# A change to a kernel

A Trainium2 kernel in raw Bass. Each change is traced through the code before it is run; then its result is given, and at the end why.

## The inputs

From the reference program:

~~~python
kernel_name = 'mk_prb_d1_jaxref_r8_6b6292'
~~~

The reference program's inputs, by name, type and shape:

~~~text
L0_attn_x: float32 [1, 1024, 256]
L0_attn_Wq: float32 [256, 2048]
L0_attn_Wk: float32 [256, 2048]
L0_attn_Wv: float32 [256, 2048]
L0_attn_Wproj: float32 [2048, 256]
L0_attn_q_rms_w: float32 [128]
L0_attn_k_rms_w: float32 [128]
L0_attn_subln_w: float32 [128]
L0_ffn_weight: float8_e4m3fn [256, 256]
L0_ffn_weight_scale: float32 []
L0_ffn_input_scale: bfloat16 []
~~~

## The kernel

This version passes the check below. Parts that the changes do not touch are left out, as marked.

~~~python
import numpy as np
import concourse.bass as bass
from concourse import mybir
from contextlib import ExitStack
def build_block(nc, x, wq, wk, wv, wproj, q_w, k_w, sub_w, ffn_w, ffn_ws, ffn_xs, out):
    f32, f32r, bf16 = mybir.dt.float32, mybir.dt.float32r, mybir.dt.bfloat16
    i32, u8 = mybir.dt.int32, mybir.dt.uint8
    ALU, ACT, AX = mybir.AluOpType, mybir.ActivationFunctionType, mybir.AxisListType
    P = 128
    T, C = x.shape[0], x.shape[1]
    D = q_w.shape[0]
    H = wq.shape[1] // D
    NT = T // P
    KT = C // P
    NPAIR = NT // 2
    EPS = 1e-5
    SCALE = float(D) ** -0.5
    BIG = 1e30
    E4M3_MAX = 448.0
    ORDER = [7, 0, 6, 1, 5, 2, 4, 3]
    GROUPS = [sorted(ORDER[:4], reverse=True), sorted(ORDER[4:], reverse=True)]
    RANK = {i: (g, GROUPS[g].index(i)) for g in range(2) for i in GROUPS[g]}
    CHUNKS = [[(j, min(j + 4, i + 1)) for j in range(0, i + 1, 4)] for i in ORDER]
    CHUNK0 = [sum(len(c) for c in CHUNKS[:s]) for s in range(NT + 1)]
    CPH = CHUNK0[NT]
    MISC = ["proj0a", "proj0b", "qkT0", "qkT1", "qkT2", "qkT3", "proj1a", "proj1b"]
    JOB_BANK = {"proj0b": "yT", "qkT0": "yT", "qkT2": "qkv", "proj1a": "qkv"}
    TAIL_BANK = {"proj0a": "small", "proj0b": None, "proj1a": "qkv", "proj1b": "big1"}
    MISC_FIRST = [m for m in MISC if m.startswith("qkT")]
    MISC_LAST = [m for m in MISC if not m.startswith("qkT")]
    MISC_TAIL = ["proj0a", "proj0b", "proj1a", "proj1b"]
    def misc_done(h, job):
        if isinstance(h, int) and h < 0:
            return int(job[3]) + 1
        if isinstance(h, int) and h == 0:
            return NPAIR + MISC_FIRST.index(job) + 1
        base = NPAIR + len(MISC_FIRST) + (h - 1) * len(MISC)
        if isinstance(h, int) and h == H - 1:
            return base + MISC_LAST.index(job) + 1
        if isinstance(h, int) and h == H:
            return base - len(MISC) + len(MISC_LAST) + MISC_TAIL.index(job) + 1
        return base + MISC.index(job) + 1
    def past(eng, sem, count):
        if not isinstance(count, int) or count > 0:
            eng.wait_ge(sem, count)
    ctx = ExitStack()
    with ctx:
        def sb(name, shape, dt=f32):
            return ctx.enter_context(nc.sbuf_tensor(name, shape, dt))
        def pb(name, shape, dt=f32):
            return ctx.enter_context(nc.psum_tensor(name, shape, dt))
        def sem(name):
            return ctx.enter_context(nc.semaphore(name))
# ... lines 54 to 80 left out
        neg_max = sb("neg_max", [P, 2, NT])
        row_sum = sb("row_sum", [P, 2, 2, 4])
        pT_hi = [sb(f"pT_hi{g}", [P, GROUPS[g][0] + 1, 4 * P], f32r) for g in range(2)]
        pT_lo = [sb(f"pT_lo{g}", [P, GROUPS[g][0] + 1, 4 * P], f32r) for g in range(2)]
        yT_hi = sb("yT_hi", [P, 2, 4 * P], f32r)
        yT_lo = sb("yT_lo", [P, 2, 4 * P], f32r)
        y_sq = sb("y_sq", [P, 2, 4 * P])
        y_blocks = sb("y_blocks", [P, 4 * P])
        y_part = sb("y_part", [P, 16])
        y_pair = sb("y_pair", [P, 4, 2, 4], f32r)
        y_pick = sb("y_pick", [P, 4, 9])
        quarters = sb("quarters", [P, P], f32r)
        quarter_row = sb("quarter_row", [P, 32])
        in_quarter = sb("in_quarter", [P, 2, 4])
        y_ms = sb("y_ms", [P, 2, 4])
        y_r = sb("y_r", [P, 2, 4])
        q_col = sb("q_col", [P, 4])
        stats = sb("stats", [P, NT, 6])
        mean_var = sb("mean_var", [P, NT, 2])
        rstd = sb("rstd", [P, NT])
        xs_b = sb("xs_b", [P, 1], bf16)
        ffn_s = sb("ffn_s", [P, 4])
# ... lines 103 to 108 left out
        score_big = pb("score_big", [P, 1024])
# ... lines 110 to 112 left out
        qkv_ps = pb("qkv_ps", [P, 512])
# ... lines 114 to 158 left out
        scores_masked = sem("scores_masked")
# ... lines 160 to 165 left out
        y_squared = sem("y_squared")
# ... lines 167 to 171 left out
        y_crossed = sem("y_crossed")
        y_picked = sem("y_picked")
        quarter_made = sem("quarter_made")
        y_meaned = sem("y_meaned")
        el2_ready = sem("el2_ready")
        y_normed = sem("y_normed")
        proj_ready = sem("proj_ready")
        misc_read = sem("misc_read")
# ... lines 180 to 187 left out
        def over_heads(eng, body):
            body(0, 0, None, 0)
            body(1, 1, 0, 1)
            with eng.Fori(1, H // 2 - 1) as pair:
                body(pair * 2, 0, pair, None)
                body(pair * 2 + 1, 1, None, pair + 1)
            body(H - 2, 0, NT - 1, None)
            body(H - 1, 1, None, None)
        def scale_qk(eng, h, k):
            eng.tensor_tensor(
                qk_n[:, k % 2], stage_of(h, k)[:, :, 0:2 * D].rearrange("p t (a d) -> p t a d", d=D),
                qk_r[:, k % 2, :].rearrange("p (t a) -> p t a", a=2).unsqueeze(3).broadcast_to([P, 2, 2, D]),
                ALU.mult).then_inc(qk_normed, 1)
        w8T_ps = misc[:, :].bitcast(bf16)
        WARM_UP = 24
        KEEP_WARM = 10
        def qkv_bank(h, k):
            return yT_ps if isinstance(h, int) and k % 2 and (h == 0 or h == 1 and k <= 5) else qkv_ps
        def xT_bank(n):
            return (pT_ps[0][:, :], pT_ps[1][:, :], misc[:, :], score_small[:, :])[n]
        def first_ps(k):
            return (misc[:, :], score_small[:, :], score_big[:, 0:4 * P], score_big[:, 4 * P:8 * P])[k]
        def stage_of(h, k):
            if isinstance(h, int) and h == 0 and k >= 2:
                room = bias[:, 1, :] if k == 2 else probs[:, 1, :]
                return room[:, 0:6 * D].rearrange("p (t n) -> p t n", t=2)
            return stage[:, k % 2]
        def squares_of(h, k):
            if isinstance(h, int) and h == 0 and k % 2:
                return y_sq[:, 0, :].rearrange("p (t n) -> p t n", t=2)
            return squares[:, :, :]
        def bank_of(h, job):
            if isinstance(h, int) and h == H:
                return TAIL_BANK[job]
            return JOB_BANK.get(job)
        def job_ps(h, job):
            return {"yT": yT_ps[:, :], "qkv": qkv_ps[:, :], "small": score_small[:, :], "big0": score_big[:, 0:4 * P],
                    "big1": score_big[:, 4 * P:8 * P]}.get(bank_of(h, job), misc[:, :])
        def sum_ps(h, g):
            if is_last(h):
                return score_big[:, 0:32] if g else qkv_ps[:, 0:32]
            return misc[:, 0:32]
        def bias_xn(t):
            return bias[:, t // 4, (t % 4) * C:(t % 4 + 1) * C]
        def is_last(h):
            return isinstance(h, int) and h == H - 1
        def score_at(i):
            w = (i + 1) * P
            if i < 4:
                return score_small, 0, [(0, w)]
            if w == 640:
                return score_big, 128, [(0, 384), (384, 640)]
            return score_big, 0, [(0, 512), (512, w)]
        @block.sync
        def _(sp):
            for n in range(4):
                quarter = slice(n * NT // 4, (n + 1) * NT // 4)
                sp.dma_start(acc[:, quarter, :], x_v[:, quarter, :]).then_inc(x_loaded[n], 16)
            def load_w(h, par):
                for n, w in enumerate((wq_v, wk_v, wv_v)):
                    sp.dma_start(w_raw[:, par, :, n * D:(n + 1) * D], w[:, :, h, :]).then_inc(w_loaded[par], 16)
            def load_wp(h, par):
                sp.dma_start(wp_raw[:, par, :], wp_v[:, h, :]).then_inc(wp_loaded[par], 16)
            load_w(0, 0)
            load_w(1, 1)
            load_wp(0, 0)
            def head(h, par, tile, after):
                if not (isinstance(h, int) and h + 2 >= H):
                    sp.wait_ge(w_split, h + 1)
                    load_w(h + 2, par)
                if not is_last(h):
                    past(sp, wp_split, h)
                    load_wp(h + 1, 1 - par)
            over_heads(sp, head)
            for g in range(2):
                for n, i in enumerate(GROUPS[g]):
                    if n % 2 == 0:
                        sp.wait_ge(misc_read, misc_done(H, f"proj{g}{'ab'[n // 2]}"))
                    sp.dma_start(out_v[:, i, :], acc[:, i, :]).then_inc(stored, 16)
            sp.wait_ge(stored, 16 * NT)
        @block.gpsimd
        def _(pool):
            steps = [0]
            def link(ins):
                steps[0] += 1
                ins.then_inc(pool_step, 1)
                pool.wait_ge(pool_step, steps[0])
            def then_x(ins, t, step):
                ins.then_inc(x_stepped, 1)
                pool.wait_ge(x_stepped, t * 3 + step)
                pool.nop(nofuse=True)
            pool.memset(minus_half[:, :], -0.5)
            link(pool.memset(ident[:, :], 0.0))
            pool.affine_select(out=ident[:, :], in_=ident[:, :], compare_op=ALU.not_equal, fill=1.0, base=0,
                               pattern=[[-1, P]], channel_multiplier=1).then_inc(const_ready, 1)
            pool.wait_ge(const_ready, 1)
            pool.tensor_copy(ident_b[:, :], ident[:, :]).then_inc(const_ready, 1)
            for h in range(H):
                pool.memset(slopes[:, h:h + 1], float(np.float32(2.0 ** (-0.5 * (h + 1)))))
            link(pool.iota(dist[:, :], pattern=[[-1, T]], base=T - P, channel_multiplier=1,
                           allow_small_or_imprecise_dtypes=True))
            pool.affine_select(out=dist[:, :], in_=dist[:, :], compare_op=ALU.is_ge, fill=BIG, base=T - P,
                               pattern=[[-1, T]], channel_multiplier=1).then_inc(const_ready, 1)
# ... lines 291 to 294 left out
            def split_w(h, par):
                pool.wait_ge(w_loaded[par], 48 * (h // 2 + 1) if isinstance(h, int) else (h - par) * 24 + 48)
                past(pool, qkv_ready, (h - 1) * NT)
                pool.nop(nofuse=True)
# ... lines 299 to 302 left out
            def split_wp(h, par):
                pool.wait_ge(wp_loaded[par], 16 * (h // 2 + 1) if isinstance(h, int) else (h - par) * 8 + 16)
                past(pool, proj_ready, (h - 1) * 4)
                pool.nop(nofuse=True)
                pool.tensor_scalar(wp_raw[:, par], wp_raw[:, par], q_col[:, 3:4], None,
                                   ALU.mult).then_inc(wp_scaled, 1)
                pool.wait_ge(wp_scaled, h + 1)
                pool.nop(nofuse=True)
# ... lines 311 to 335 left out
            def clip_x(t):
                tokens = slice(t * P, (t + 1) * P) if isinstance(t, int) else bass.ds(t * P, P)
                flat = x_u[:, :].rearrange("p (k t) -> p k t", t=P)
                then_x(pool.tensor_tensor(flat, xT_hi[:, :, tokens].bitcast(f32), xT_lo[:, :, tokens].bitcast(f32), ALU.add), t, 1)
                then_x(pool.tensor_scalar(x_u[:, :], x_u[:, :], ffn_s[:, 1:2], 1.0, ALU.mult, ALU.mult), t, 2)
                pool.tensor_scalar(x_u[:, :], x_u[:, :], E4M3_MAX, -E4M3_MAX, ALU.min, ALU.max).then_inc(x_clipped, 1)
# ... lines 342 to 348 left out
            def norm_y(h, g):
                pool.wait_ge(y_meaned, 2 * h + g + 1)
                pool.tensor_tensor(y_r[:, g, :], y_ms[:, g, :], minus_half[:, 0:4], ALU.pow).then_inc(y_normed, 1)
            def split_y(h, g):
                pool.wait_ge(y_summed, 2 * h + g + 1)
                past(pool, y_crossed, 2 * h + g)
                pool.nop(nofuse=True)
                part = y_part[:, :].rearrange("p (r c) -> p r c", c=4)
                pool.tensor_copy(y_pair[:, :, 0, :], part).then_inc(y_part_hi, 1)
                pool.wait_ge(y_part_hi, 2 * h + g + 1)
                pool.nop(nofuse=True)
                pool.tensor_tensor(y_pair[:, :, 1, :], part, y_pair[:, :, 0, :].bitcast(f32),
                                   ALU.subtract).then_inc(y_paired, 1)
# ... lines 362 to 372 left out
            pool.wait_ge(xT_read, 2 * KT)
            def head(h, par, tile, after):
                first, last = isinstance(h, int) and h == 0, is_last(h)
                if tile is not None:
                    round_x(tile)
                if not first:
                    split_y(h - 1, 0)
                if not (isinstance(h, int) and h + 2 >= H):
                    split_w(h + 2, par)
                if not first:
                    norm_y(h - 1, 0)
                if not last:
                    for k in range(NPAIR - 1):
                        split_v(h + 1, 1 - par, k)
                        norm_qk(h + 1, k)
                        if k == 0 and not first:
                            split_y(h - 1, 1)
                    split_v(h + 1, 1 - par, NPAIR - 1)
                    norm_qk(h + 1, NPAIR - 1)
                else:
                    split_y(h - 1, 1)
                if not first:
                    norm_y(h - 1, 1)
                split_wp(h, par)
                if after is not None:
                    if first:
                        pool.wait_ge(ffn_scaled, 1)
                    clip_x(after)
            over_heads(pool, head)
            split_y(H - 1, 0)
            norm_y(H - 1, 0)
            split_y(H - 1, 1)
            norm_y(H - 1, 1)
        @block.tensor
        def _(pe):
            def product(dst, a_hi, a_lo, b_hi, b_lo, start=True, stop=True):
                pe.matmul(dst, a_hi, b_hi, start=start, stop=False)
                pe.matmul(dst, a_hi, b_lo, start=False, stop=False)
                return pe.matmul(dst, a_lo, b_hi, start=False, stop=stop)
            def bank_free(h, job):
                if isinstance(h, int) and h < 0:
                    return
                tail = isinstance(h, int) and h == H
                jobs = MISC_TAIL if tail else MISC_LAST if is_last(h) else MISC
                if isinstance(h, int) and h == 0:
                    jobs = MISC_FIRST
                bank = bank_of(h, job)
                if tail and bank in ("small", "big0", "big1"):
                    pe.wait_ge(scores_masked, NT * H)
                    return
                same = [m for m in jobs[:jobs.index(job)] if bank_of(h, m) == bank]
                if job == "proj0a" and not tail:
                    pe.wait_ge(y_picked, 2 * h - 1)
                if job == "qkT1" or tail and bank == "qkv":
                    past(pe, y_picked, 2 * h - 1 if tail else 2 * h)
                if same:
                    pe.wait_ge(misc_read, misc_done(h, same[-1]))
                elif bank == "qkv":
                    pe.wait_ge(qkv_read, NT * (min(h + 2, H) if isinstance(h, int) else h + 2))
                elif bank == "yT" and isinstance(h, int) and h == 0:
                    pe.wait_ge(qkv_read, NT + 6)
                elif bank == "yT":
                    pe.wait_ge(y_split, 2 * h)
                else:
                    before = "qkT3" if isinstance(h, int) and h <= 1 else "proj1b"
                    pe.wait_ge(misc_read, misc_done(h - 1, before))
            def project(h, par, k):
                if k == 0:
                    pe.wait_ge(w_split, h + 1)
                past(pe, qkv_read, NT * h + k - (1 if isinstance(h, int) and (h == 0 or h == 1 and 1 <= k <= 6) else 0))
                if k == 0 and not (isinstance(h, int) and h <= 1):
                    pe.wait_ge(misc_read, misc_done(h - 2, "proj1a" if not (isinstance(h, int) and h == 2) else "qkT2"))
                for kt in range(KT):
                    at = (slice(None), kt, slice(k * P, (k + 1) * P))
                    last = product(qkv_bank(h, k)[:, 0:3 * D], xT_hi[at], xT_lo[at], w_hi[:, par, kt], w_lo[:, par, kt],
                                   start=kt == 0, stop=kt == KT - 1)
                last.then_inc(qkv_ready, 1)
# ... lines 450 to 458 left out
            def score(h, par, s):
                i, n = ORDER[s], NT * h + s
                if s == 0:
                    pe.wait_ge(misc_read, misc_done(h - 1, "qkT3"))
                past(pe, scores_masked, n - 1)
                ps, at, parts = score_at(i)
# ... lines 465 to 478 left out
            def attend(h, par, g, half):
                nj = GROUPS[g][0] + 1
                weight = [sum(i >= j for i in GROUPS[g]) for j in range(nj)]
                cut = next(j for j in range(nj + 1) if 2 * sum(weight[:j]) >= sum(weight))
                if half == 0:
                    pe.wait_ge(pT_split, CPH * h + CHUNK0[4 * (g + 1)])
                    pe.wait_ge(v_split, NPAIR * (h + 1))
                    past(pe, y_split, 2 * h + g)
                    if g == 0:
                        pe.wait_ge(misc_read, misc_done(h, "proj0b" if is_last(h) else "qkT0"))
                for j in range(0, cut) if half == 0 else range(cut, nj):
                    w = weight[j] * P
                    last = product(yT_ps[:, 0:w], v_hi[:, par, j, :], v_lo[:, par, j, :],
                                   pT_hi[g][:, j, 0:w], pT_lo[g][:, j, 0:w], start=j == 0, stop=j == nj - 1)
                if half == 1:
                    last.then_inc(yT_ready, 1)
            def sum_y(h, g):
                pe.wait_ge(y_paired, 2 * h + g + 1)
                past(pe, y_picked, 2 * h + g)
                if is_last(h) and g == 0:
                    pe.wait_ge(misc_read, misc_done(h, "proj1a"))
                elif is_last(h):
                    pe.wait_ge(scores_masked, NT * H)
                elif g == 0:
                    pe.wait_ge(misc_read, misc_done(h, "qkT3" if isinstance(h, int) and h == 0 else "proj1b"))
                else:
                    pe.wait_ge(misc_read, misc_done(h + 1, "proj0a"))
                if isinstance(h, int) and (h, g) == (0, 0):
                    pe.wait_ge(w8T_read, 1)
                pe.matmul(sum_ps(h, g), quarters[:, :], y_pair[:, :, :, :].rearrange("p r l c -> p (r l c)"),
                          start=True, stop=True).then_inc(y_crossed, 1)
            def project_out(h, par, g, half, now):
                bank_free(now, f"proj{g}{'ab'[half]}")
                if isinstance(now, int) and now == 1 and (g, half) == (0, 0):
                    pe.wait_ge(w8T_read, 1)
                if half == 0:
                    pe.wait_ge(y_split, 2 * h + g + 1)
                    pe.wait_ge(wp_split, h + 1)
                for r in (2 * half, 2 * half + 1):
                    at = (slice(None), g, slice(r * P, (r + 1) * P))
                    last = product(job_ps(h + 1, f"proj{g}{'ab'[half]}")[:, (r % 2) * C:(r % 2 + 1) * C], yT_hi[at], yT_lo[at],
                                   wp_hi[:, par], wp_lo[:, par])
                last.then_inc(proj_ready, 1)
            pe.wait_ge(const_ready, 2)
            def warm(count):
                for _ in range(count):
                    pe.matmul(score_big[:, 0:4 * P], ident_b[:, :], ident_b[:, :].unsqueeze(1).broadcast_to([P, 4, P]),
                              start=True, stop=True)
            warm(WARM_UP)
            def transpose_x(n):
                half, kt = n // KT, n % KT
                pe.wait_ge(xn_ready, 4 * half + 4)
                for t in range(4):
                    last = pe.transpose(xT_bank(n)[:, t * P:(t + 1) * P],
                                        bias_xn(4 * half + t)[:, kt * P:(kt + 1) * P], ident[:, :])
                last.then_inc(xT_ready, 1)
# ... lines 535 to 553 left out
            def transpose_w8():
                pe.wait_ge(wb_ready, 1)
                pe.wait_ge(misc_read, misc_done(0, "qkT3"))
                for o in range(KT):
                    for i in range(KT):
# ... lines 559 to 561 left out
            def ffn(h, t):
                pe.wait_ge(xq_ready, t + 1)
                pe.wait_ge(y_split, 2 * h)
                for kt in range(KT):
                    last = pe.matmul(yT_ps[:, 0:C], xqT[:, kt, :], w8T[:, kt, :], start=kt == 0, stop=kt == KT - 1)
                last.then_inc(ffn_ready, 1)
            def head(h, par, tile, after):
                first, last = isinstance(h, int) and h == 0, is_last(h)
                for s in range(NT):
                    if s == 2 and not last and not first:
                        project(h + 1, 1 - par, 2)
                    if s < NT - 1:
                        score(h, par, s + 1)
                    elif not last:
                        score(h + 1, 1 - par, 0)
                    if s == 0:
                        if not last and not first:
                            project(h + 1, 1 - par, 0)
                        if not first:
                            attend(h - 1, 1 - par, 1, 0)
                    if s == 1:
                        if not first:
                            sum_y(h - 1, 0)
                        if not last and not first:
                            project(h + 1, 1 - par, 1)
                        if not first:
                            attend(h - 1, 1 - par, 1, 1)
                    if s == 3 and tile is not None:
                        ffn(h, tile)
                    if s in (2, 3, 4):
                        if not last and s > 2:
                            project(h + 1, 1 - par, 2 * s - 2)
                        if s == 4 and not last:
                            transpose_qk(h + 1, 1 - par, 0, h)
                            transpose_qk(h + 1, 1 - par, 1, h)
                        if s < 4 and not first:
                            if s == 3 and tile is not None:
                                pe.wait_ge(ffn_added, tile + 1)
                            if s == 3:
                                sum_y(h - 1, 1)
                            project_out(h - 1, 1 - par, 0, s - 2, h)
                        if not last:
                            project(h + 1, 1 - par, 2 * s - 1)
                    if s == 5:
                        attend(h, par, 0, 0)
                        if not last:
                            transpose_qk(h + 1, 1 - par, 2, h)
                    if s == 6:
                        if not last:
                            transpose_qk(h + 1, 1 - par, 3, h)
                        attend(h, par, 0, 1)
                        if not first:
                            project_out(h - 1, 1 - par, 1, 0, h)
                    if s == 7 and last:
                        project_out(h - 1, 1 - par, 1, 1, h)
                    transpose_probs(h, s)
                    if s == 7 and first:
                        transpose_w8()
                    if s == 7 and not first and not last:
                        project_out(h - 1, 1 - par, 1, 1, h)
            over_heads(pe, head)
            project_out(H - 1, 1, 0, 0, H)
            sum_y(H - 1, 0)
            attend(H - 1, 1, 1, 0)
            attend(H - 1, 1, 1, 1)
            project_out(H - 1, 1, 0, 1, H)
            sum_y(H - 1, 1)
            project_out(H - 1, 1, 1, 0, H)
            project_out(H - 1, 1, 1, 1, H)
        @block.scalar
        def _(act):
            def copy_qkv(h, k):
                n, pair = NT * h + k, NPAIR * h + k // 2
                act.wait_ge(qkv_ready, n + 1)
                if k % 2 == 0 and not (isinstance(h, int) and h == 0):
                    last = k // 2 + 1 if isinstance(h, int) and h == 1 and k <= 2 else pair - 1
                    act.wait_ge(v_split, last)
                    act.wait_ge(qk_normed, last)
                act.activation(stage_of(h, k // 2)[:, k % 2, :], qkv_bank(h, k)[:, 0:3 * D], ACT.Copy).then_inc(qkv_read, 1)
            def square_qk(h, k):
                n = NPAIR * h + k
                act.wait_ge(qkv_read, 2 * n + 2)
                past(act, qk_meansq, n - (1 if isinstance(h, int) and h == 0 else 0))
                act.activation(squares_of(h, k), stage_of(h, k)[:, :, 0:2 * D], ACT.Square).then_inc(qk_squared, 1)
            def qk_hi(h, par, k):
                ps = first_ps(k) if isinstance(h, int) and h == 0 else job_ps(0, f"qkT{k}")
                act.wait_ge(qkT_ready, NPAIR * h + k + 1)
                at = slice(2 * k * P, (2 * k + 2) * P)
                act.activation(qT_hi[:, par, at], ps[:, 0:2 * P], ACT.Copy, scale=q_col[:, 2:3])
                act.activation(kT_hi[:, par, at], ps[:, 2 * P:4 * P], ACT.Copy).then_inc(qkT_hi_done, 1)
            def exps(h, par, s):
                i, n = ORDER[s], NT * h + s
                g, r = RANK[i]
                act.wait_ge(scores_masked, n + 1)
                act.activation(probs[:, s % 2, 0:(i + 1) * P], probs[:, s % 2, 0:(i + 1) * P], ACT.Exp,
                               bias=neg_max[:, par, s:s + 1], scale=-1.0,
                               accum_out=row_sum[:, par, g, r:r + 1]).then_inc(probs_ready, 1)
            def probs_hi(h, s):
                g, r = RANK[ORDER[s]]
                for k, (a, b) in enumerate(CHUNKS[s]):
                    act.wait_ge(pT_ready, CPH * h + CHUNK0[s] + k + 1)
                    act.activation(pT_hi[g][:, a:b, r * P:(r + 1) * P],
                                   pT_ps[(CHUNK0[s] + k) % 2][:, 0:(b - a) * P].rearrange("p (j t) -> p j t", t=P),
                                   ACT.Copy).then_inc(pT_hi_done, 1)
            def square_y(h, g):
                act.wait_ge(yT_ready, 2 * h + g + 1)
                past(act, y_turned, 2 * h + g - 1)
                act.activation(y_sq[:, g, :], yT_ps[:, :], ACT.Square).then_inc(y_squared, 1)
            def y_hi(h, g):
                act.activation(yT_hi[:, g, :], yT_ps[:, :], ACT.Copy).then_inc(y_hi_done, 1)
            def make_bias(h, par):
                past(act, scores_masked, NT * (h - 1))
                if isinstance(h, int) and h == 1:
                    act.wait_ge(v_split, NPAIR)
                act.activation(bias[:, par, :], dist[:, :], ACT.Copy, scale=slopes[:, bass.ds(h, 1)]
                               ).then_inc(bias_ready, 1)
            act.dma_start(q_col[:, 0:1], q_w).then_inc(small_loaded, 16)
            act.dma_start(q_col[:, 1:2], k_w).then_inc(small_loaded, 16)
            act.dma_start(q_col[:, 3:4], sub_w).then_inc(small_loaded, 16)
            act.dma_start(xs_b[:, :], ffn_xs.broadcast_to([P, 1])).then_inc(small_loaded, 16)
# ... lines 682 to 685 left out
            def round_xT(n):
                half, kt = n // KT, n % KT
                act.wait_ge(xT_ready, n + 1)
                act.activation(xT_hi[:, kt, half * 512:(half + 1) * 512], xT_bank(n),
                               ACT.Copy).then_inc(xT_hi_done, 1)
# ... lines 691 to 701 left out
            for k in range(NPAIR):
                qk_hi(0, 0, k)
                if k == 1:
                    copy_qkv(1, 0)
                    make_bias(0, 0)
                if k == 2:
                    copy_qkv(1, 1)
            square_qk(1, 0)
            def head(h, par, tile, after):
                first, last = isinstance(h, int) and h == 0, is_last(h)
                for s in range(NT):
                    if s % 2:
                        exps(h, par, s)
                    if s > 0:
                        probs_hi(h, s - 1)
                    elif not first:
                        probs_hi(h - 1, NT - 1)
                    if s == 2 and not first:
                        square_y(h - 1, 1)
                    if s in (1, 2, 3, 4) and not last and not (first and s == 1):
                        copy_qkv(h + 1, [0, 1, 2, 4, 6][s])
                    if s == 6 and not last:
                        qk_hi(h + 1, 1 - par, 2)
                    if s == 0 and not last and not first:
                        copy_qkv(h + 1, 0)
                    if s % 2 == 0:
                        exps(h, par, s)
                    if s == 4 and not last:
                        qk_hi(h + 1, 1 - par, 0)
                    if s == 1 and not last and not first:
                        square_qk(h + 1, 0)
                    if s == 5 and not last:
                        make_bias(h + 1, 1 - par)
                    if s == 2 and not first:
                        y_hi(h - 1, 1)
                    if s in (2, 3, 4) and not last:
                        copy_qkv(h + 1, 2 * s - 1)
                        square_qk(h + 1, s - 1)
                    if s == 4 and not last:
                        qk_hi(h + 1, 1 - par, 1)
                    if s == 6 and not last:
                        qk_hi(h + 1, 1 - par, 3)
                    if isinstance(h, int) and (h, s) == (1, 0):
                        act.wait_ge(w8T_ready, 1)
                        act.activation(w8T[:, :, :].rearrange("p k o -> p (k o)"), w8T_ps[:, 0:KT * C],
                                       ACT.Copy).then_inc(w8T_read, 1)
                    if s == 7:
                        if first:
                            act.wait_ge(wb_ready, 1)
                        square_y(h, 0)
                        y_hi(h, 0)
            over_heads(act, head)
            probs_hi(H - 1, NT - 1)
            square_y(H - 1, 1)
            y_hi(H - 1, 1)
        @block.vector
        def _(dve):
            steps = [0]
            def link(ins):
                steps[0] += 1
                ins.then_inc(dve_step, 1)
                dve.wait_ge(dve_step, steps[0])
            def mean_squares(h, k):
                n = NPAIR * h + k
                dve.wait_ge(qk_squared, n + 1)
                past(dve, qk_normed, n - 1)
                dve.tensor_reduce(qk_ms[:, k % 2, :], squares_of(h, k).rearrange("p t (a d) -> p (t a) d", d=D),
                                  AX.X, ALU.add).then_inc(qk_summed, 1)
                dve.wait_ge(qk_summed, n + 1)
                dve.tensor_scalar(qk_ms[:, k % 2, :], qk_ms[:, k % 2, :], 1.0 / D, EPS,
                                  ALU.mult, ALU.add).then_inc(qk_meansq, 1)
            def qk_lo(h, par, k):
                ps = first_ps(k) if isinstance(h, int) and h == 0 else job_ps(0, f"qkT{k}")
                dve.wait_ge(qkT_hi_done, NPAIR * h + k + 1)
                at = slice(2 * k * P, (2 * k + 2) * P)
                dve.scalar_tensor_tensor(qT_lo[:, par, at], ps[:, 0:2 * P], q_col[:, 2:3],
                                         qT_hi[:, par, at].bitcast(f32), ALU.mult, ALU.subtract)
                dve.tensor_tensor(kT_lo[:, par, at], ps[:, 2 * P:4 * P], kT_hi[:, par, at].bitcast(f32),
                                  ALU.subtract).then_inc(misc_read, 1)
            def mask(h, par, s):
                i, n = ORDER[s], NT * h + s
                ps, at, _ = score_at(i)
                w = (i + 1) * P
                dve.wait_ge(scores_ready, n + 1)
                if s == 0:
                    dve.wait_ge(bias_ready, h + 1)
                if s == 1 and isinstance(h, int) and h == 0:
                    dve.wait_ge(v_split, NPAIR)
                s2, h2 = (s - 2, h) if s >= 2 else (s - 2 + NT, h - 1)
                past(dve, pT_ready, CPH * h2 + CHUNK0[s2 + 1])
                dve.nop(nofuse=True)
                dve.tensor_tensor_reduce(out=probs[:, s % 2, 0:w], in0=ps[:, at:at + w],
                                         in1=bias[:, par, (NT - 1 - i) * P:(NT - 1 - i) * P + w],
                                         scale=1.0, scalar=3.0e38, op0=ALU.add, op1=ALU.min,
                                         accum_out=neg_max[:, par, s:s + 1]).then_inc(scores_masked, 1)
            def probs_lo(h, s):
                g, r = RANK[ORDER[s]]
                for k, (a, b) in enumerate(CHUNKS[s]):
                    dve.wait_ge(pT_hi_done, CPH * h + CHUNK0[s] + k + 1)
                    dve.tensor_tensor(pT_lo[g][:, a:b, r * P:(r + 1) * P],
                                      pT_ps[(CHUNK0[s] + k) % 2][:, 0:(b - a) * P].rearrange("p (j t) -> p j t", t=P),
                                      pT_hi[g][:, a:b, r * P:(r + 1) * P].bitcast(f32),
                                      ALU.subtract).then_inc(pT_split, 1)
            def y_lo(h, g):
                dve.wait_ge(y_hi_done, 2 * h + g + 1)
                dve.tensor_tensor(yT_lo[:, g, :], yT_ps[:, :], yT_hi[:, g, :].bitcast(f32),
                                  ALU.subtract).then_inc(y_split, 1)
            def part_y(h, g):
                n = 2 * h + g
                dve.wait_ge(y_squared, n + 1)
                dve.transpose(y_blocks[:, :], y_sq[:, g, :]).then_inc(y_turned, 1)
                dve.wait_ge(y_turned, n + 1)
                past(dve, y_paired, n)
                dve.nop(nofuse=True)
                dve.tensor_reduce(y_part[:, :], y_blocks[:, :].rearrange("p (b j) -> p b j", j=32),
                                  AX.X, ALU.add).then_inc(y_summed, 1)
            def y_mean(h, par, g):
                n = 2 * h + g
                dve.scalar_tensor_tensor(y_pick[:, :, 8], row_sum[:, par, g, :], EPS, row_sum[:, par, g, :],
                                         ALU.mult, ALU.mult).then_inc(el2_ready, 1)
                dve.wait_ge(y_crossed, n + 1)
                dve.tensor_tensor(y_pick[:, :, 0:8], sum_ps(h, g).rearrange("p (r n) -> p r n", n=8),
                                  in_quarter[:, :, :].rearrange("p l c -> p (l c)").unsqueeze(1).broadcast_to([P, 4, 8]),
                                  ALU.mult).then_inc(y_picked, 1)
                dve.wait_ge(el2_ready, n + 1)
                dve.wait_ge(y_picked, n + 1)
                past(dve, y_normed, n - 1)
                dve.nop(nofuse=True)
                dve.tensor_reduce(y_ms[:, g, :], y_pick[:, :, :], AX.X, ALU.add).then_inc(y_meaned, 1)
            def add_out(h, g, half):
                dve.wait_ge(proj_ready, 4 * h + 2 * g + half + 1)
                dve.wait_ge(y_normed, 2 * h + g + 1)
                for r in (2 * half, 2 * half + 1):
                    t = GROUPS[g][r]
                    last = dve.scalar_tensor_tensor(acc[:, t, :], job_ps(h + 1, f"proj{g}{'ab'[half]}")[:, (r % 2) * C:(r % 2 + 1) * C],
                                                    y_r[:, g, r:r + 1], acc[:, t, :], ALU.mult, ALU.add)
                last.then_inc(misc_read, 1)
            def tiles_of(half):
                return range(half * NT // 2, (half + 1) * NT // 2)
            def moments(half):
                for t in tiles_of(half):
                    if t % 2 == 0:
                        dve.wait_ge(x_loaded[t // 2], 16)
                    last = dve.bn_stats(stats[:, t, :], acc[:, t, :])
                link(last)
            def variances(half):
                for t in tiles_of(half):
                    last = dve.bn_aggr(mean_var[:, t, :], stats[:, t, :])
                link(last)
                at = slice(tiles_of(half)[0], tiles_of(half)[-1] + 1)
                dve.tensor_scalar(rstd[:, at], mean_var[:, at, 1], EPS, None, ALU.add).then_inc(var_ready, 1)
            def normed(half):
                dve.wait_ge(rstd_ready, half + 1)
                for t in tiles_of(half):
                    dve.tensor_scalar(bias_xn(t), acc[:, t, :], mean_var[:, t, 0:1], rstd[:, t:t + 1],
                                      ALU.subtract, ALU.mult).then_inc(xn_ready, 1)
            def split_xT(n):
                half, kt = n // KT, n % KT
                at = slice(half * 512, (half + 1) * 512)
                dve.wait_ge(xT_hi_done, n + 1)
                dve.tensor_tensor(xT_lo[:, kt, at], xT_bank(n), xT_hi[:, kt, at].bitcast(f32),
                                  ALU.subtract).then_inc(xT_read, 1)
            def quarter_tables():
                dve.wait_ge(const_ready, 1)
                dve.tensor_reduce(quarter_row[:, :], ident[:, :].rearrange("p (a i) -> p i a", i=32),
                                  AX.X, ALU.add).then_inc(quarter_made, 1)
                dve.tensor_reduce(in_quarter[:, 0, :], ident[:, :].rearrange("p (c i) -> p c i", i=32),
                                  AX.X, ALU.add).then_inc(quarter_made, 1)
                dve.wait_ge(quarter_made, 2)
                dve.tensor_scalar(quarters[:, :].rearrange("p (c i) -> p c i", i=32),
# ... lines 872 to 885 left out
            dve.scalar_tensor_tensor(q_col[:, 2:3], q_col[:, 0:1], -SCALE, q_col[:, 1:2],
                                     ALU.mult, ALU.mult).then_inc(wq_col_ready, 1)
            split_xT(2)
            split_xT(3)
            def step_of_x(t):
                dve.wait_ge(x_clipped, t + 1)
                dve.tensor_scalar(x_m[:, :].bitcast(i32), x_u[:, :].bitcast(i32), 0x7F800000, None,
                                  ALU.bitwise_and).then_inc(x_masked, 1)
                dve.wait_ge(x_masked, t + 1)
                dve.tensor_scalar(x_m[:, :], x_m[:, :], 2.0 ** -6, 1.5 * 2.0 ** 20, ALU.max,
                                  ALU.mult).then_inc(x_step_ready, 1)
            code, sign, mag = y_sq[:, 0, :].bitcast(i32), y_sq[:, 0, :], y_sq[:, 1, :]
            wide = wb[:, :, :].rearrange("p k i -> p (k i)")
            def decode_w8(s):
# ... lines 900 to 913 left out
                if s == 6:
                    link(dve.tensor_tensor(mag, mag, wide, ALU.min))
                    dve.scalar_tensor_tensor(wide, sign, 1.0, mag, ALU.add, ALU.mult).then_inc(wb_ready, 1)
            def norm_first(k):
                dve.wait_ge(qk_r_ready, k + 1)
                past(dve, qkT_ready, k - 1)
                scale_qk(dve, 0, k)
# ... lines 921 to 924 left out
            norm_first(1)
            mean_squares(0, 3)
            qk_lo(0, 0, 0)
            norm_first(2)
            norm_first(3)
            qk_lo(0, 0, 1)
            qk_lo(0, 0, 2)
            qk_lo(0, 0, 3)
            mask(0, 0, 0)
            def add_ffn(t):
                dve.wait_ge(ffn_ready, t + 1)
                rows = acc[:, t, :] if isinstance(t, int) else acc[:, bass.ds(t, 1), :].rearrange("p t c -> p (t c)")
                dve.scalar_tensor_tensor(rows, yT_ps[:, 0:C], ffn_s[:, 3:4], rows, ALU.mult, ALU.add
                                         ).then_inc(ffn_added, 1)
            def head(h, par, tile, after):
                first, last = isinstance(h, int) and h == 0, is_last(h)
                for s in range(NT):
                    if s == 3 and tile is not None:
                        add_ffn(tile)
                    if s in (3, 5) and not last:
                        mean_squares(h + 1, 1 if s == 3 else 3)
                    if s > 0:
                        probs_lo(h, s - 1)
                    if s == 5 and not last:
                        qk_lo(h + 1, 1 - par, 1)
                    if s == 6 and not last:
                        qk_lo(h + 1, 1 - par, 2)
                    if s == NT - 1:
                        y_lo(h, 0)
                        probs_lo(h, NT - 1)
                    if s < NT - 1:
                        mask(h, par, s + 1)
                    elif not last:
                        mask(h + 1, 1 - par, 0)
                    if first:
                        decode_w8(s)
                    if first and s == 4:
                        link(dve.tensor_copy(ffn_s[:, 0:1], xs_b[:, :]))
                        link(dve.reciprocal(ffn_s[:, 1:2], ffn_s[:, 0:1]))
                        dve.tensor_tensor(ffn_s[:, 3:4], ffn_s[:, 0:1], ffn_s[:, 2:3], ALU.mult).then_inc(ffn_scaled, 1)
                    if s == 0 and not first:
                        if not (isinstance(h, int) and h == 1):
                            add_out(h - 2, 1, 1)
                    if s == 1 and not first:
                        y_mean(h - 1, 1 - par, 0)
                    if s == 0 and tile is not None:
                        step_of_x(tile)
                    if s == 0 and not first:
                        part_y(h - 1, 0)
                    if s == 2 and not first:
                        part_y(h - 1, 1)
                    if s == 4 and not last:
                        qk_lo(h + 1, 1 - par, 0)
                    if s == 6 and not last:
                        qk_lo(h + 1, 1 - par, 3)
                    if s == 1 and not last:
                        mean_squares(h + 1, 0)
                    if s in (2, 3) and not first:
                        add_out(h - 1, 0, s - 2)
                    if s == 3 and not first:
                        y_mean(h - 1, 1 - par, 1)
                    if s == 3 and not last:
                        mean_squares(h + 1, 2)
                    if s == 2 and not first:
                        y_lo(h - 1, 1)
                    if s == 6 and not first:
                        add_out(h - 1, 1, 0)
            over_heads(dve, head)
            add_out(H - 2, 1, 1)
            part_y(H - 1, 0)
            y_mean(H - 1, 1, 0)
            add_out(H - 1, 0, 0)
            y_lo(H - 1, 1)
            part_y(H - 1, 1)
            add_out(H - 1, 0, 1)
            y_mean(H - 1, 1, 1)
            add_out(H - 1, 1, 0)
            add_out(H - 1, 1, 1)
def kernel(L0_attn_x, L0_attn_Wq, L0_attn_Wk, L0_attn_Wv, L0_attn_Wproj, L0_attn_q_rms_w, L0_attn_k_rms_w,
           L0_attn_subln_w, L0_ffn_weight, L0_ffn_weight_scale, L0_ffn_input_scale):
    import concourse.bacc as bacc
    from concourse.bass_utils import run_bass_kernel_spmd
    nc = bacc.Bacc("TRN2", target_bir_lowering=False, num_devices=1)
# ... lines 1008 to 1018 left out
    for name, a in shaped.items():
        a = np.ascontiguousarray(a)
        arrays["in_" + name] = a
        aps[name] = nc.dram_tensor("in_" + name, a.shape, mybir.dt.from_np(a.dtype), kind="ExternalInput").ap()
    rows, cols = shaped["x"].shape
    out = nc.dram_tensor("out", (rows, cols), mybir.dt.float32, kind="ExternalOutput").ap()
# ... lines 1025 to 1028 left out
~~~

## The check

Each version is built for the chip and then run in the instruction-level simulator with its race detector on. The run must end, and the outputs must be finite and agree with the reference within bounds. A version can fail by a data race, a semaphore race, a deadlock, NaN or inf, wrong values, a read of memory that it has not written, or a refusal by the build. The simulator fills memory that was never written with NaN and refuses most reads of bytes that still belong to an earlier tile.

## Change 1, to the kernel above

~~~diff
--- before.py
+++ after.py
@@ -90,6 +90,7 @@
         y_pair = sb("y_pair", [P, 4, 2, 4], f32r)
         y_pick = sb("y_pick", [P, 4, 9])
         quarters = sb("quarters", [P, P], f32r)
+        ones = sb("ones", [P, 1])
         quarter_row = sb("quarter_row", [P, 32])
         in_quarter = sb("in_quarter", [P, 2, 4])
         y_ms = sb("y_ms", [P, 2, 4])
@@ -225,7 +226,7 @@
                     "big1": score_big[:, 4 * P:8 * P]}.get(bank_of(h, job), misc[:, :])
         def sum_ps(h, g):
             if is_last(h):
-                return score_big[:, 0:32] if g else qkv_ps[:, 0:32]
+                return score_big[:, 0:4] if g else qkv_ps[:, 0:4]
             return misc[:, 0:32]
         def bias_xn(t):
             return bias[:, t // 4, (t % 4) * C:(t % 4 + 1) * C]
@@ -277,6 +278,7 @@
                 pool.wait_ge(x_stepped, t * 3 + step)
                 pool.nop(nofuse=True)
             pool.memset(minus_half[:, :], -0.5)
+            pool.memset(ones[:, :], 1.0)
             link(pool.memset(ident[:, :], 0.0))
             pool.affine_select(out=ident[:, :], in_=ident[:, :], compare_op=ALU.not_equal, fill=1.0, base=0,
                                pattern=[[-1, P]], channel_multiplier=1).then_inc(const_ready, 1)
@@ -399,9 +401,7 @@
                         pool.wait_ge(ffn_scaled, 1)
                     clip_x(after)
             over_heads(pool, head)
-            split_y(H - 1, 0)
             norm_y(H - 1, 0)
-            split_y(H - 1, 1)
             norm_y(H - 1, 1)
         @block.tensor
         def _(pe):
@@ -492,14 +492,20 @@
                                    pT_hi[g][:, j, 0:w], pT_lo[g][:, j, 0:w], start=j == 0, stop=j == nj - 1)
                 if half == 1:
                     last.then_inc(yT_ready, 1)
+            def sum_last_y(g):
+                pe.wait_ge(y_squared, 2 * (H - 1) + g + 1)
+                if g == 0:
+                    pe.wait_ge(misc_read, misc_done(H - 1, "proj1a"))
+                else:
+                    pe.wait_ge(scores_masked, NT * H)
+                for r in range(4):
+                    last = pe.matmul(sum_ps(H - 1, g)[:, r:r + 1], y_sq[:, g, r * P:(r + 1) * P], ones[:, 0:1],
+                                     start=True, stop=True)
+                last.then_inc(y_crossed, 1)
             def sum_y(h, g):
                 pe.wait_ge(y_paired, 2 * h + g + 1)
                 past(pe, y_picked, 2 * h + g)
-                if is_last(h) and g == 0:
-                    pe.wait_ge(misc_read, misc_done(h, "proj1a"))
-                elif is_last(h):
-                    pe.wait_ge(scores_masked, NT * H)
-                elif g == 0:
+                if g == 0:
                     pe.wait_ge(misc_read, misc_done(h, "qkT3" if isinstance(h, int) and h == 0 else "proj1b"))
                 else:
                     pe.wait_ge(misc_read, misc_done(h + 1, "proj0a"))
@@ -580,11 +586,10 @@
                         if not first:
                             attend(h - 1, 1 - par, 1, 0)
                     if s == 1:
-                        if not first:
-                            sum_y(h - 1, 0)
                         if not last and not first:
                             project(h + 1, 1 - par, 1)
                         if not first:
+                            sum_y(h - 1, 0)
                             attend(h - 1, 1 - par, 1, 1)
                     if s == 3 and tile is not None:
                         ffn(h, tile)
@@ -621,11 +626,11 @@
                         project_out(h - 1, 1 - par, 1, 1, h)
             over_heads(pe, head)
             project_out(H - 1, 1, 0, 0, H)
-            sum_y(H - 1, 0)
+            sum_last_y(0)
             attend(H - 1, 1, 1, 0)
             attend(H - 1, 1, 1, 1)
             project_out(H - 1, 1, 0, 1, H)
-            sum_y(H - 1, 1)
+            sum_last_y(1)
             project_out(H - 1, 1, 1, 0, H)
             project_out(H - 1, 1, 1, 1, H)
         @block.scalar
@@ -667,8 +672,11 @@
                 act.wait_ge(yT_ready, 2 * h + g + 1)
                 past(act, y_turned, 2 * h + g - 1)
                 act.activation(y_sq[:, g, :], yT_ps[:, :], ACT.Square).then_inc(y_squared, 1)
-            def y_hi(h, g):
+            def y_hi(h, par, g):
                 act.activation(yT_hi[:, g, :], yT_ps[:, :], ACT.Copy).then_inc(y_hi_done, 1)
+                past(act, y_meaned, 2 * h + g)
+                act.activation(y_pick[:, :, 8], row_sum[:, par, g, :], ACT.Square,
+                               scale=EPS ** 0.5).then_inc(el2_ready, 1)
             def make_bias(h, par):
                 past(act, scores_masked, NT * (h - 1))
                 if isinstance(h, int) and h == 1:
@@ -710,12 +718,16 @@
             def head(h, par, tile, after):
                 first, last = isinstance(h, int) and h == 0, is_last(h)
                 for s in range(NT):
-                    if s % 2:
+                    if s % 2 and s != 5:
                         exps(h, par, s)
                     if s > 0:
                         probs_hi(h, s - 1)
                     elif not first:
                         probs_hi(h - 1, NT - 1)
+                    if s == 5:
+                        exps(h, par, s)
+                        if not last:
+                            qk_hi(h + 1, 1 - par, 1)
                     if s == 2 and not first:
                         square_y(h - 1, 1)
                     if s in (1, 2, 3, 4) and not last and not (first and s == 1):
@@ -733,12 +745,10 @@
                     if s == 5 and not last:
                         make_bias(h + 1, 1 - par)
                     if s == 2 and not first:
-                        y_hi(h - 1, 1)
+                        y_hi(h - 1, 1 - par, 1)
                     if s in (2, 3, 4) and not last:
                         copy_qkv(h + 1, 2 * s - 1)
                         square_qk(h + 1, s - 1)
-                    if s == 4 and not last:
-                        qk_hi(h + 1, 1 - par, 1)
                     if s == 6 and not last:
                         qk_hi(h + 1, 1 - par, 3)
                     if isinstance(h, int) and (h, s) == (1, 0):
@@ -749,11 +759,11 @@
                         if first:
                             act.wait_ge(wb_ready, 1)
                         square_y(h, 0)
-                        y_hi(h, 0)
+                        y_hi(h, par, 0)
             over_heads(act, head)
             probs_hi(H - 1, NT - 1)
             square_y(H - 1, 1)
-            y_hi(H - 1, 1)
+            y_hi(H - 1, 1, 1)
         @block.vector
         def _(dve):
             steps = [0]
@@ -817,8 +827,12 @@
                                   AX.X, ALU.add).then_inc(y_summed, 1)
             def y_mean(h, par, g):
                 n = 2 * h + g
-                dve.scalar_tensor_tensor(y_pick[:, :, 8], row_sum[:, par, g, :], EPS, row_sum[:, par, g, :],
-                                         ALU.mult, ALU.mult).then_inc(el2_ready, 1)
+                if is_last(h):
+                    dve.wait_ge(y_crossed, n + 1)
+                    dve.wait_ge(el2_ready, n + 1)
+                    dve.scalar_tensor_tensor(y_ms[:, g, :], sum_ps(h, g), 1.0 / D, y_pick[:, :, 8],
+                                             ALU.mult, ALU.add).then_inc(y_meaned, 1)
+                    return
                 dve.wait_ge(y_crossed, n + 1)
                 dve.tensor_tensor(y_pick[:, :, 0:8], sum_ps(h, g).rearrange("p (r n) -> p r n", n=8),
                                   in_quarter[:, :, :].rearrange("p l c -> p (l c)").unsqueeze(1).broadcast_to([P, 4, 8]),
@@ -931,8 +945,9 @@
             qk_lo(0, 0, 2)
             qk_lo(0, 0, 3)
             mask(0, 0, 0)
-            def add_ffn(t):
+            def add_ffn(h, t):
                 dve.wait_ge(ffn_ready, t + 1)
+                dve.wait_ge(misc_read, misc_done(h, "proj0a"))
                 rows = acc[:, t, :] if isinstance(t, int) else acc[:, bass.ds(t, 1), :].rearrange("p t c -> p (t c)")
                 dve.scalar_tensor_tensor(rows, yT_ps[:, 0:C], ffn_s[:, 3:4], rows, ALU.mult, ALU.add
                                          ).then_inc(ffn_added, 1)
@@ -940,7 +955,7 @@
                 first, last = isinstance(h, int) and h == 0, is_last(h)
                 for s in range(NT):
                     if s == 3 and tile is not None:
-                        add_ffn(tile)
+                        add_ffn(h, tile)
                     if s in (3, 5) and not last:
                         mean_squares(h + 1, 1 if s == 3 else 3)
                     if s > 0:
@@ -971,31 +986,28 @@
                         step_of_x(tile)
                     if s == 0 and not first:
                         part_y(h - 1, 0)
-                    if s == 2 and not first:
-                        part_y(h - 1, 1)
                     if s == 4 and not last:
                         qk_lo(h + 1, 1 - par, 0)
                     if s == 6 and not last:
                         qk_lo(h + 1, 1 - par, 3)
                     if s == 1 and not last:
                         mean_squares(h + 1, 0)
+                    if s == 2 and not first:
+                        part_y(h - 1, 1)
+                        y_lo(h - 1, 1)
                     if s in (2, 3) and not first:
                         add_out(h - 1, 0, s - 2)
                     if s == 3 and not first:
                         y_mean(h - 1, 1 - par, 1)
                     if s == 3 and not last:
                         mean_squares(h + 1, 2)
-                    if s == 2 and not first:
-                        y_lo(h - 1, 1)
                     if s == 6 and not first:
                         add_out(h - 1, 1, 0)
             over_heads(dve, head)
             add_out(H - 2, 1, 1)
-            part_y(H - 1, 0)
             y_mean(H - 1, 1, 0)
             add_out(H - 1, 0, 0)
             y_lo(H - 1, 1)
-            part_y(H - 1, 1)
             add_out(H - 1, 0, 1)
             y_mean(H - 1, 1, 1)
             add_out(H - 1, 1, 0)
~~~

### Trace

1. The diff, hunk by hunk:
   - SBUF gains `ones` [P, 1].
   - `sum_ps` for the last head narrows from 32 columns to 4, in `qkv_ps` (g=0) and `score_big` (g=1).
   - Pool gains a memset of `ones` and loses both last-head `split_y` calls.
   - PE gains `sum_last_y`, `sum_y` loses its last-head branches, and `sum_y(h-1,0)` moves behind `project(h+1,..,1)`. The tail calls `sum_last_y`.
   - ACT `y_hi` takes `par` and writes `y_pick[:, :, 8]`, incrementing `el2_ready`. `exps(5)` moves behind `probs_hi(4)`, and `qk_hi(..,1)` moves from s=4 to s=5.
   - DVE `y_mean` loses the `el2_ready` producer and gains a last-head branch with an early return.
   - `add_ffn` waits on `misc_read`. `part_y` and `y_lo` for (h-1,1) move, and both tail `part_y` calls go.

2. `ones` and the new matmul. Pool issues the memset before the `ident` work that leads to `const_ready`. PE waits `const_ready` at 2 and uses `ones` only in the tail. The stationary operand is `y_sq[:, g, r*P:(r+1)*P]`, 128 channels by 128 tokens, and the moving operand is [128,1]. Both are fp32 in SBUF, and the output is [128,1] fp32 in PSUM. Do four `start=True` matmuls in one bank spoil each other? The Trainium skill's PSUM page says that such a matmul clears bits over the bank and leaves the data. Each column is a complete sum with nothing accumulated later, so the four columns survive.

3. Value of the last-head mean. The old form was a pooled mean plus EPS times row_sum squared. The new one is `sum_ps * 1/D + y_pick[:, :, 8]`, and ACT writes Square(sqrt(EPS)*row_sum), the same number. One operand is in PSUM and one in SBUF, which is legal on DVE. The algebra holds.

4. `y_pick` column 8 across engines. Could ACT overwrite it while DVE still reads? `y_hi(h,par,g)` has `past(act, y_meaned, 2 * h + g)`, so the reader of the previous n has finished. For (h-1,1) at ACT s=2 the wait is 2(h-1)+1, given by `y_mean(h-1,0)` at DVE s=1. For (h,0) at s=7 it is 2h, given by `y_mean(h-1,1)` at DVE s=3. Both come before anything in DVE that needs this ACT step. DVE waits `el2_ready` at n+1 before reading, and its columns 0:8 are disjoint. `row_sum` is written by ACT exps several steps earlier. Their results pass through `probs_ready`, the transposes and `yT_ready` (which `square_y` awaits) before the new read, though the transpose wait is in an unseen line.

5. Moved ACT work at s=5. DVE at s=5 runs `mean_squares(3)`, `probs_lo(4)`, then `qk_lo(1)`, which needs `qkT_hi_done`. ACT offers `probs_hi(4)`, `exps(5)`, `qk_hi(1)`. `exps(5)` needs `mask(5)`, issued in DVE's s=4 trip. Nothing here waits on DVE's later `mask(6)`. PE's transpose 3 is at s=6. No cycle appears, and the order of `qk_hi` is still 0,1,2,3.

6. Moved DVE and PE work. `y_lo(h-1,1)` now precedes `add_out(h-1,0,0)` at s=2. It needs the copy in `y_hi` at ACT s=2, which needs `attend` half 1 from PE s=1; the `y_meaned` from DVE s=1 holds back the column-8 write behind that copy, not the copy. Both are earlier. `sum_y(h-1,0)` on PE still follows `split_y(h-1,0)`, which `part_y` at DVE s=0 feeds. The `add_ffn` wait for h=1 is `misc_done(1,"proj0a")` = 4+4+0+0+1 = 9, supplied by `add_out(0,0,0)` in DVE's s=2 trip, ahead of s=3. It is satisfied.

7. Waits tied to the removed blocks:
   - `part_y(H-1,*)` incremented `y_turned` and `y_summed`. The remaining reader is `square_y(H-1,1)`, with `past(act, y_turned, 2*h+g-1)` = 2H-2. `part_y` through (H-2,1) gives exactly 2(H-1) = 2H-2, so this closes.
   - `y_summed` was read by `split_y` and `y_paired` by `sum_y`. Both tail calls are gone.
   - `y_crossed` is still incremented by `sum_last_y`, to 2H-1 and 2H, which `y_mean` wants.
   - `y_meaned` is incremented in the new branch, so both `norm_y` calls proceed.
   - The dropped `past(dve, y_normed, n - 1)` guarded `y_ms`. The DVE waits on `y_normed` in `add_out(H-2,..)` already cover the two readers.

8. `y_picked` remains. Its only printed increment is the `tensor_tensor` with `.then_inc(y_picked, 1)` in `y_mean`. For the last head the new branch issues its `scalar_tensor_tensor` with `.then_inc(y_meaned, 1)` and executes `return` before that line. Heads 0 to H-2 give two increments each, so the final value is 2(H-1) = 2H-2.

9. Who waits above that? `sum_y` waits at most `past(pe, y_picked, 2*h+g)` with h=H-2, g=1, which is 2H-3. Non-tail `proj0a` waits 2h-1, at most 2H-3 for h=H-1. In the tail, `project_out(H-1, 1, 1, 0, H)` calls `bank_free(H, "proj1a")`. There `tail` is true and `TAIL_BANK["proj1a"]` is `"qkv"`, so the early return for small, big0 and big1 is not taken. The line `if job == "qkT1" or tail and bank == "qkv":` then runs `past(pe, y_picked, 2 * h - 1 if tail else 2 * h)` with h=H, a wait for 2H-1.

10. Does anything meet that wait? In the old code `y_mean(H-1,1,0)` brought the count to 2(H-1)+1 = 2H-1. Now the count stops at 2H-2, one short, and the diff does not touch `bank_free`. For an illustrative H=8, the wait is 15 and the final value is 14. The omitted functions prepare weights, queries, scores and transposes. None is shown to touch `y_picked`, and the printed `y_mean` is complete.

11. Consequence. PE stops before `proj1a`, so `proj_ready` never reaches 4(H-1)+3. DVE stays in `add_out(H-1,1,0)`, and `misc_read` never reaches `misc_done(H,"proj1a")`. SP's wait before storing group 1 is never met. Earlier tail steps do run: `sum_last_y(0)` has `misc_done(H-1,"proj1a")` from DVE s=6, `sum_last_y(1)` has `y_squared` = 2H from ACT, and `proj0b` goes to misc after `add_out(H-2,1,1)`.

12. Weighing. No race was found before the tail: column 8 is guarded on both sides, and `qkv_ps[:, 0:4]` is written only after `misc_read` shows the earlier `proj1a` drained. The starved wait is certain on every schedule, being a plain count that is never reached. The forecast is a hang on PE at the tail's `y_picked` wait.

Verdict before the run: it deadlocks (chance of passing: 3 in 100).

### Result

The version deadlocked.

~~~text
DeadlockException: Deadlock detected!
simulate(): machine quiescent with 5 timeline(s) still parked — deadlock:
  The program has branches, so an instruction said to be still to come may never run.
  Core 0: PE is stuck at I-2689 (EventSemaphore, just before kernel.py:409): y_picked (Sem163) is 30 and must be >= 31. Everything found on this core that adds to it has run; DVE I-4550 (TensorTensor, kernel.py:837) is the last in program order.
  Core 0: PL is stuck at I-4630 (EventSemaphore, just after kernel.py:353): barrier_Pool_Activation_PE_DVE_SP_gather (Sem96) is 1 and must be >= 4. SP I-4627 (Drain, just after kernel.py:267) would add 1, but comes 5 instructions after I-126, where SP is stuck; 2 more instructions would add to it.
  Core 0: ACT is stuck at I-4622 (EventSemaphore, just after kernel.py:678): barrier_Pool_Activation_PE_DVE_SP_release (Sem97) is 0 and must be >= 1. PL I-4631 (EventSemaphore) would add 4, but comes 1 instruction after I-4630, where PL is stuck.
  Core 0: SP is stuck at I-126 (DMACopy, kernel.py:267): misc_read (Sem169) is 126 and must be >= 127. DVE I-4611 (TensorScalarPtr, kernel.py:850) would add 1, but comes 2 instructions after I-4609, where DVE is stuck; 1 more instruction would add to it.
  Core 0: DVE is stuck at I-4609 (EventSemaphore, just before kernel.py:850): proj_ready (Sem168) is 62 and must be >= 63. PE I-2696 (Matmult, kernel.py:411) would add 1, but comes 7 instructions after I-2689, where PE is stuck; 1 more instruction would add to it.
~~~

## Trying a fix

Steps 8 to 10 found it: PE is stuck on `y_picked`, 30 against 31, which with H=16 is 2H-2 against 2H-1. The tail wait in `bank_free` needs the last head's reader, which now signals only `y_meaned`. DVE (62 of 63) and SP (126 of 127) follow.

~~~diff
--- before.py
+++ after.py
@@ -424,6 +424,8 @@
                 if job == "proj0a" and not tail:
                     pe.wait_ge(y_picked, 2 * h - 1)
-                if job == "qkT1" or tail and bank == "qkv":
-                    past(pe, y_picked, 2 * h - 1 if tail else 2 * h)
+                if tail and bank == "qkv":
+                    pe.wait_ge(y_meaned, 2 * h - 1)
+                elif job == "qkT1":
+                    past(pe, y_picked, 2 * h)
                 if same:
                     pe.wait_ge(misc_read, misc_done(h, same[-1]))
~~~

`y_mean(H-1,1,0)` reads `qkv_ps[:, 0:4]` and raises `y_meaned` to 31, so PE starts `proj1a` after that read. Its producer needs only `sum_last_y(0)` and ACT's earlier column 8, so no cycle arises. The increment to 32 may precede PE's wait, but follows the counted one through `y_normed` in `add_out(H-1,0,0)`. No other printed wait asks `y_picked` above 30. A race or value error in the tail, hidden by the hang, remains the risk. Chance of passing: 88 in 100.

The patched version passed the check.

The pass confirms the replaced wait and shows that the hang hid no second fault that this check finds; it was not run on a chip. The patch cures the fault: PE takes the bank only after the new reader has finished. It adds no wait beyond the one it replaces, and keeps the whole change. The `qkT1` wait keeps its count, and no other printed wait needs mending.

## Why change 1 failed

By the code, a wait for a count is met only if the increments that remain can reach it. Before the change, the last head's `tensor_tensor` in `y_mean` read the sum out of the bank and also raised `y_picked`, so the tail wait both had its count and protected that read. The early `return` took away the increment. A chip would hang too, since the shortfall is in the program's own semaphore count; that was not run.

The trace in hindsight. The forecast was right, and for the real cause. Steps 8 to 10 decided it; the trace's 15 and 14 were for an illustrative H=8, where the kernel has H=16. Step 11's 4(H-1)+3 is the 63 that the message prints.

Step 4 left part of the `row_sum` order to an unseen line, and step 10 relied on omitted functions not touching `y_picked`. The message bears out the latter, naming DVE I-4550 as the last adder in program order. The patched version keeps the moved ACT, DVE and PE work of steps 4 to 6, and the check raises nothing against its order.

To carry over. When one case of a function gets an early return, list every semaphore that the skipped lines increment and search for waits on it elsewhere, including in helpers the diff leaves alone, comparing the new final count with the largest wait.
